# Final stage: attention-output loads paced by the projection counter on the sync queue, and residual, folded-weight and bias loads moved to the GpSimd queue

A Trainium2 kernel in raw Bass, reviewed for correctness before it was run.

## The reference

~~~python
import numpy as np
import jax
import jax.numpy as jnp
def _softmax(x, axis=-1):
    return jax.nn.softmax(x, axis=axis)
def _gelu(x):
    return jax.nn.gelu(x, approximate=True)
def _silu(x):
    return jax.nn.silu(x)
def _sigmoid(x):
    return jax.nn.sigmoid(x)
def _layernorm(x, axis=-1, eps=1e-05):
    m = jnp.mean(x, axis=axis, keepdims=True)
    v = jnp.var(x, axis=axis, keepdims=True)
    return (x - m) / jnp.sqrt(v + eps)
def _scatter_add(tgt, idx, src, axis=0):
    return tgt.at[idx].add(src)
def _segment_sum(src, seg, n):
    return jax.ops.segment_sum(src, seg, n)
kernel_name = 'mk_hybrid_d1_jaxref_r4_beceff'
def setup_inputs(seed: int=0):
    np.random.seed(seed)
    _w = jnp.asarray
    def _L0_attn_a_setup():
        import jax, jax.numpy as jnp
        import numpy as np
        import math
        _OFFSETS = list(range(41)) + [128, 96, 384]
        key = jax.random.key(seed)
        B, T, C, H = (1, 512, 256, 16)
        HD = C // H
        J = len(_OFFSETS)
        k0, k1, k2, k3 = jax.random.split(key, 4)
        x = jax.random.normal(k0, (B, T, C), jnp.float32)
        w_qkv = jax.random.normal(k1, (C, 3 * C), jnp.float32) / math.sqrt(C)
        w_out = jax.random.normal(k2, (C, C), jnp.float32) / math.sqrt(C)
        delta_vals = jnp.log1p(jnp.asarray(_OFFSETS, jnp.float32))
        alphas = jnp.concatenate([jnp.linspace(0.2, 2.0, H - 1) * 1.5, jnp.array([1.0], jnp.float32)])
        pos_bias = -delta_vals[:, None] * alphas[None, :]
        scale_embed = 0.05 * jax.random.normal(k3, (J, HD), jnp.float32)
        if_gain = jnp.ones((H,), jnp.float32)
        return {'x': x, 'w_qkv': w_qkv, 'w_out': w_out, 'pos_bias': pos_bias, 'scale_embed': scale_embed, 'if_gain': if_gain}
    _L0_attn_a_in = _L0_attn_a_setup()
    def _L0_attn_b_setup():
        import jax, jax.numpy as jnp
        import numpy as np
        B, L, D = (2, 512, 256)
        H = 16
        DH = D // H
        def rope_tables(seq_len, dim):
            inv_freq = 1.0 / 10000.0 ** (jnp.arange(0, dim, 2, dtype=jnp.float32) / dim)
            t = jnp.arange(seq_len, dtype=jnp.float32)
            freqs = jnp.outer(t, inv_freq)
            emb = jnp.concatenate([freqs, freqs], -1)
            return (jnp.cos(emb), jnp.sin(emb))
        def rotate_half(x):
            x1, x2 = (x[..., :x.shape[-1] // 2], x[..., x.shape[-1] // 2:])
            return jnp.concatenate([-x2, x1], axis=-1)
        key = jax.random.key(seed)
        k1, k2, k3 = jax.random.split(key, 3)
        x = jax.random.normal(k1, (B, L, D), dtype=jnp.float32)
        Wqkv = jax.random.normal(k2, (D, 3 * D), dtype=jnp.float32) / np.sqrt(D)
        Wo = jax.random.normal(k3, (D, D), dtype=jnp.float32) / np.sqrt(D)
        return {'x': x, 'Wqkv': Wqkv, 'Wo': Wo}
    _L0_attn_b_in = _L0_attn_b_setup()
    def _L0_ffn_setup():
        import jax, jax.numpy as jnp
        import numpy as np
        NUM_GEMMS = 8
        HIDDEN = 256
        INTER = 1024
        key = jax.random.key(seed)
        k_x, k_w1, k_b1, k_w2, k_b2 = jax.random.split(key, 5)
        x = jax.random.normal(k_x, (8, 512, HIDDEN), dtype=jnp.float32)
        s1 = 1.0 / np.sqrt(HIDDEN)
        s2 = 1.0 / np.sqrt(INTER)
        W1 = jax.random.uniform(k_w1, (NUM_GEMMS, INTER, HIDDEN), jnp.float32, -s1, s1)
        b1 = jax.random.uniform(k_b1, (NUM_GEMMS, INTER), jnp.float32, -s1, s1)
        W2 = jax.random.uniform(k_w2, (NUM_GEMMS, HIDDEN, INTER), jnp.float32, -s2, s2)
        b2 = jax.random.uniform(k_b2, (NUM_GEMMS, HIDDEN), jnp.float32, -s2, s2)
        return {'x': x, 'W1': W1, 'b1': b1, 'W2': W2, 'b2': b2}
    _L0_ffn_in = _L0_ffn_setup()
    _d = {'L0_attn_a_x': _L0_attn_a_in['x'], 'L0_attn_a_w_qkv': _L0_attn_a_in['w_qkv'], 'L0_attn_a_w_out': _L0_attn_a_in['w_out'], 'L0_attn_a_pos_bias': _L0_attn_a_in['pos_bias'], 'L0_attn_a_scale_embed': _L0_attn_a_in['scale_embed'], 'L0_attn_a_if_gain': _L0_attn_a_in['if_gain'], 'L0_attn_b_Wqkv': _L0_attn_b_in['Wqkv'], 'L0_attn_b_Wo': _L0_attn_b_in['Wo'], 'L0_ffn_W1': _L0_ffn_in['W1'], 'L0_ffn_b1': _L0_ffn_in['b1'], 'L0_ffn_W2': _L0_ffn_in['W2'], 'L0_ffn_b2': _L0_ffn_in['b2']}
    _x0 = _d['L0_attn_a_x']
    _d['L0_attn_a_x'] = jax.random.normal(jax.random.fold_in(jax.random.key(seed), 1), (2, 2048, 256), dtype=_x0.dtype)
    del _x0
    return _d
def reference(L0_attn_a_x, L0_attn_a_w_qkv, L0_attn_a_w_out, L0_attn_a_pos_bias, L0_attn_a_scale_embed, L0_attn_a_if_gain, L0_attn_b_Wqkv, L0_attn_b_Wo, L0_ffn_W1, L0_ffn_b1, L0_ffn_W2, L0_ffn_b2):
    def _L0_attn_a_ref(x, w_qkv, w_out, pos_bias, scale_embed, if_gain):
        import jax, jax.numpy as jnp
        import numpy as np
        import math
        _OFFSETS = list(range(41)) + [128, 96, 384]
        B, T, C = x.shape
        H = if_gain.shape[0]
        HD = C // H
        deltas = jnp.asarray(_OFFSETS)
        qkv = x @ w_qkv
        q, k, v = jnp.split(qkv, 3, axis=-1)
        q = q.reshape(B, T, H, HD).transpose(0, 2, 1, 3)
        k = k.reshape(B, T, H, HD).transpose(0, 2, 1, 3)
        v = v.reshape(B, T, H, HD).transpose(0, 2, 1, 3)
        idx = jnp.arange(T)[:, None] - deltas[None, :]
        valid = idx >= 0
        idxc = jnp.maximum(idx, 0)
        k_g = k[:, :, idxc]
        v_g = v[:, :, idxc]
        k_mod = k_g * (1.0 + scale_embed)
        scale = 1.0 / math.sqrt(HD)
        scores = jnp.einsum('bhtd,bhtjd->bhtj', q, k_mod) * scale
        scores = scores + pos_bias.T[None, :, None, :]
        scores = jnp.where(valid[None, None], scores, jnp.finfo(scores.dtype).min)
        attn = jax.nn.softmax(scores, axis=-1)
        out = jnp.einsum('bhtj,bhtjd->bhtd', attn, v_g)
        out = out * if_gain[None, :, None, None]
        out = out.transpose(0, 2, 1, 3).reshape(B, T, C)
        return out @ w_out
    def _L0_attn_b_ref(x, Wqkv, Wo):
        import jax, jax.numpy as jnp
        import numpy as np
        B, L, D = (2, 512, 256)
        H = 16
        DH = D // H
        def rope_tables(seq_len, dim):
            inv_freq = 1.0 / 10000.0 ** (jnp.arange(0, dim, 2, dtype=jnp.float32) / dim)
            t = jnp.arange(seq_len, dtype=jnp.float32)
            freqs = jnp.outer(t, inv_freq)
            emb = jnp.concatenate([freqs, freqs], -1)
            return (jnp.cos(emb), jnp.sin(emb))
        def rotate_half(x):
            x1, x2 = (x[..., :x.shape[-1] // 2], x[..., x.shape[-1] // 2:])
            return jnp.concatenate([-x2, x1], axis=-1)
        b, l, d = x.shape
        qkv = (x @ Wqkv).reshape(b, l, 3, H, DH)
        q, k, v = (qkv[:, :, 0], qkv[:, :, 1], qkv[:, :, 2])
        cos, sin = rope_tables(l, DH)
        cos = cos[:, None, :]
        sin = sin[:, None, :]
        q = q * cos + rotate_half(q) * sin
        k = k * cos + rotate_half(k) * sin
        scale = DH ** (-0.5)
        scores = jnp.einsum('bqhd,bkhd->bhqk', q, k) * scale
        attn = jax.nn.softmax(scores, axis=-1)
        out = jnp.einsum('bhqk,bkhd->bqhd', attn, v)
        out = out.reshape(b, l, d)
        return out @ Wo
    def _L0_ffn_ref(x, W1, b1, W2, b2):
        import jax, jax.numpy as jnp
        import numpy as np
        NUM_GEMMS = 8
        HIDDEN = 256
        INTER = 1024
        orig_shape = x.shape
        token_num = int(np.prod(orig_shape[:-1]))
        m = token_num // NUM_GEMMS
        xg = x.reshape(NUM_GEMMS, m, HIDDEN)
        h1 = jnp.einsum('gmh,goh->gmo', xg, W1) + b1[:, None, :]
        h2 = jnp.einsum('gmo,gho->gmh', h1, W2) + b2[:, None, :]
        return h2.reshape(orig_shape)
    x = L0_attn_a_x
    x = x + _L0_attn_a_ref(_layernorm(x, axis=-1), L0_attn_a_w_qkv, L0_attn_a_w_out, L0_attn_a_pos_bias, L0_attn_a_scale_embed, L0_attn_a_if_gain)
    x = x + _L0_ffn_ref(_layernorm(x, axis=-1), L0_ffn_W1, L0_ffn_b1, L0_ffn_W2, L0_ffn_b2)
    x = x + _L0_attn_b_ref(_layernorm(x, axis=-1), L0_attn_b_Wqkv, L0_attn_b_Wo)
    x = x + _L0_ffn_ref(_layernorm(x, axis=-1), L0_ffn_W1, L0_ffn_b1, L0_ffn_W2, L0_ffn_b2)
    return x
_drawn_inputs = setup_inputs
def setup_inputs(seed=0):
    import zlib
    import numpy as np
    out = dict(_drawn_inputs(seed))
    spreads = {'L0_attn_a_if_gain': (1.0, 0.2)}
    factors = {'L0_attn_a_scale_embed': 3.544}
    for name, (base, spread) in spreads.items():
        noise = np.random.default_rng([zlib.crc32(name.encode()), seed]).standard_normal(out[name].shape)
        drawn = base * np.exp(spread * noise) if base else spread * noise
        out[name] = jnp.asarray(drawn.astype(out[name].dtype))
    for name, factor in factors.items():
        out[name] = (out[name] * factor).astype(out[name].dtype)
    return out
~~~

## The kernel before

This version passed the check below.

Parts that the change does not touch are left out, as marked.

~~~python
from contextlib import ExitStack
import numpy as np
import concourse.bass as bass
from concourse import mybir
F32 = mybir.dt.float32
BF16 = mybir.dt.bfloat16
ALU = mybir.AluOpType
ACT = mybir.ActivationFunctionType
AX_X = mybir.AxisListType.X
P = 128
BATCH, T, C = 2, 2048, 256
H, HD = 16, 16
KC = C // P
CH = 512
NCH = T // CH
TILES = CH // P
OFFSETS = list(range(41)) + [128, 96, 384]
J = len(OFFSETS)
NEAR = 41
PAD = 384
GRP, HG = 4, H // 4
SLOT = 32
INTER = 1024
NG = 8
EPS = 1e-5
PARTS = 3
BANK_J = 16
BANKS = [min(BANK_J, J - BANK_J * k) for k in range((J + BANK_J - 1) // BANK_J)]
EBW = 3 * P - 1
Q_STACK = [0, 0, 0, 1, 1, 2]
K_STACK = [0, 1, 2, 0, 1, 0]
KROWS = 6 * HD
PRODUCTS = [(c, bank, r, g) for c in range(KC) for bank in range(len(BANKS)) for r in range(4)
            for g in range(BANKS[bank] // 4)]
POOL_SHARE = 36
ON_POOL = [(k * POOL_SHARE) % len(PRODUCTS) < POOL_SHARE for k in range(len(PRODUCTS))]
N_DVE, N_POOL = ON_POOL.count(False), ON_POOL.count(True)
RING = 4
SUMMED = []
for _unit in range(KC * len(BANKS)):
    _n = sum(1 for c, bank, _, _ in PRODUCTS if c * len(BANKS) + bank <= _unit)
    SUMMED.append((ON_POOL[:_n].count(False), ON_POOL[:_n].count(True)))
END = len(PRODUCTS)
PE_TAIL = ([(2 * i + 1, "y", i) for i in range(KC * HG)]
# ... lines 45 to 49 left out
DVE_TAIL = [(17, "add", 0), (22, "center", 0), (29, "inverse", 0), (33, "normalise", 0), (43, "update", 0),
            (48, "center", 1), (54, "inverse", 1), (58, "normalise", 1), (69, "rope", 0), (78, "rope", 1),
            (END - 1, "rope", 2), (END, "rope", 3)]
ACT_TAIL = [(16, "scores", 0), (24, "square", 0), (28, "root", 0), (32, "scores", 1), (44, "scores", 2),
# ... lines 54 to 58 left out
def fold_ffn(nc, W1, W2T, b1, b2, mt_d, bc_d):
    OC = INTER // P
    with ExitStack() as ctx:
        sb = lambda n, s, d: ctx.enter_context(nc.sbuf_tensor(n, s, d))
        sem = lambda n: ctx.enter_context(nc.semaphore(n))
# ... lines 64 to 69 left out
        ps = ctx.enter_context(nc.psum_tensor("fold_ps", [P, 2, 4, CH], F32))
        loaded = [sem("fold_loaded0"), sem("fold_loaded1")]
        mm_done, evac, stored = sem("fold_mm"), sem("fold_evac"), sem("fold_stored")
        start = sem("fold_start")
        block = ctx.enter_context(nc.Block())
        @block.sync
        def _(sp):
            with sp.Fori(0, NG // 2) as i:
                for s in range(2):
                    g = i * 2 + s
# ... lines 80 to 85 left out
        def _(pe):
            pe.wait_ge(start, 1)
            pe.sem_inc(mm_done, 2)
            with pe.Fori(0, NG // 2) as i:
                for s in range(2):
                    pe.wait_ge(loaded[s], i * 64 + 64)
# ... lines 92 to 101 left out
        def _(dve):
            dve.sem_inc(start, 1)
            dve.sem_inc(evac, 2)
            dve.sem_inc(stored, 64)
            with dve.Fori(0, NG // 2) as i:
                for s in range(2):
                    dve.wait_ge(mm_done, i * 2 + s + 3)
                    dve.wait_ge(stored, i * 64 + 64)
                    dve.tensor_copy(mt[:, s], ps[:, s, 0:KC, 0:C])
                    dve.tensor_tensor(bc[:, s], ps[0:1, s, 2, 0:C], b2s[:, s], ALU.add).then_inc(evac, 1)
        @block.scalar
        def _(act):
            with act.Fori(0, NG // 2) as i:
                for s in range(2):
                    g = i * 2 + s
                    act.wait_ge(evac, i * 2 + s + 3)
                    act.dma_start(mt_d[g + 1].rearrange("(k p) n -> p k n", p=P), mt[:, s]).then_inc(stored, 16)
                    act.dma_start(bc_d[g + 1].unsqueeze(0), bc[:, s]).then_inc(stored, 16)
            act.dma_start(mt_d[0].rearrange("(k p) n -> p k n", p=P), mt[:, 1]).then_inc(stored, 16)
            act.dma_start(bc_d[0].unsqueeze(0), bc[:, 1]).then_inc(stored, 16)
            act.wait_ge(stored, 64 + 32 * NG + 32)
class LayerNorm:
    def __init__(self, sb, sem, PS, ones, spread, eps):
# ... lines 125 to 158 left out
    def back(self, pe, n, banks):
        pe.wait_ge(self.rs_ready, n)
        for q in range(TILES):
            mm = pe.matmul(self.PS[:, banks[0], q * P:(q + 1) * P], self.spread[:, q, :], self.rs[:, :],
                           start=True, stop=True)
        mm.then_inc(self.rs_ps, 1)
    def normalise(self, dve, n, banks):
        dve.wait_ge(self.rs_ps, n)
        dve.tensor_tensor(self.xn[:, :, :], self.xm[:, :, :], self.wide(banks[0]), ALU.mult).then_inc(self.xn_ready, 1)
def local_stage(nc, I, D):
    with ExitStack() as ctx:
        sb = lambda n, s, d: ctx.enter_context(nc.sbuf_tensor(n, s, d))
        sem = lambda n: ctx.enter_context(nc.semaphore(n))
        PS = ctx.enter_context(nc.psum_tensor("PSa", [P, 8, CH], F32))
        TP = PS[:, 3, :].bitcast(BF16).rearrange("p (h t) -> p h t", h=8)
# ... lines 174 to 191 left out
        xh = sb("xh", [P, KC, CH], F32)
        xc = sb("xc", [P, KC, CH], F32)
        cosc = sb("cosc", [P, CH], F32)
        sinc = sb("sinc", [P, CH], F32)
        mtc = sb("mtc", [P, KC, C], F32)
        bcc = sb("bcc", [P, KC], F32)
        qT = sb("qT", [P, KC, CH], F32)
        kT = sb("kT", [P, KC, PAD + T], F32)
# ... lines 200 to 233 left out
        far_step, far_ready, pv_ps, o_sb = sem("far_step"), sem("far_ready"), sem("pv_ps"), sem("o_sb")
        y_ps, ffn_ps, x_updated, dve_step = sem("y_ps"), sem("ffn_ps"), sem("x_updated"), sem("dve_step")
        qkb_ps, qkb_read, rope_cast, rope_rest, qparts_ready = (
            sem("qkb_ps"), sem("qkb_read"), sem("rope_cast"), sem("rope_rest"), sem("qparts_ready"))
# ... lines 238 to 241 left out
        HEAD_BANKS, TAIL_BANKS = (0, 1), (4, 5)
# ... lines 243 to 245 left out
        TAIL_LOADS = 16 * 5
        N_CONST = 12 + 8 + GRP * HG
        @block.sync
        def _(sp):
# ... lines 250 to 275 left out
            def tail_loads(s):
                cols = bass.ds(s * CH, CH)
                sp.wait_ge(x_stored, s * 16)
                sp.dma_start(xc[:, :, :], I["xT"][:, cols].rearrange("(k p) t -> p k t", p=P)).then_inc(tail_ld, 16)
                sp.dma_start(cosc[:, :], I["cosT"][:, cols]).then_inc(tail_ld, 16)
                sp.dma_start(sinc[:, :], I["sinT"][:, cols]).then_inc(tail_ld, 16)
                sp.dma_start(mtc[:, :, :], D["mt_d"][s].rearrange("(k p) n -> p k n", p=P)).then_inc(tail_ld, 16)
                sp.dma_start(bcc[:, :], D["bc_d"][s].rearrange("(k p) -> p k", p=P),
                             allow_slow_non_contiguous=True).then_inc(tail_ld, 16)
            def tail_stores(s):
                cols = bass.ds(s * CH, CH)
                sp.wait_ge(x_updated, s * 2 + 2)
                sp.dma_start(D["x_d"][:, cols].rearrange("(k p) t -> p k t", p=P), xc[:, :, :]).then_inc(x_stored, 16)
                sp.wait_ge(vb_sb, s * 2 + 2)
                sp.dma_start(D["vb_d"][cols, :].rearrange("(k p) n -> p k n", p=P),
                             vb[:, :, :, :].rearrange("p k h d -> p k (h d)")).then_inc(vb_stored, 16)
            with sp.Fori(0, BATCH) as b:
                with sp.Fori(0, NCH) as n:
                    it = b * NCH + n
                    tail_loads(it)
                    sp.wait_ge(v_sb, it * 2 + 2)
                    sp.dma_start(D["v_d"][b, bass.ds(n * CH + PAD, CH), :].rearrange("(k p) n -> p k n", p=P),
                                 vnew[:, :, :, :].rearrange("p k h d -> p k (h d)")).then_inc(v_stored, 16)
                    sp.wait_ge(v_stored, it * 16 + 16)
                    sp.dma_start(v7[:, :, :, :].rearrange("p k h d -> p k (h d)"),
                                 D["v_d"][b, bass.ds(n * CH, CH + PAD), :].rearrange("(k p) n -> p k n", p=P)).then_inc(v_ld, 16)
                    sp.dma_start(v96[:, :, :, :].rearrange("p k h d -> p k (h d)"),
                                 D["v_d"][b, bass.ds(n * CH + PAD - 96, CH), :].rearrange("(k p) n -> p k n", p=P)).then_inc(v_ld, 16)
                    sp.wait_ge(ln.centered, head_ln(it))
                    sp.dma_start(xh[:, :, :], I["xT"][:, bass.ds(it * CH + 2 * CH, CH)]
                                 .rearrange("(k p) t -> p k t", p=P)).then_inc(head_ld, 16)
                    tail_stores(it)
# ... lines 308 to 315 left out
        def _(pool):
# ... lines 317 to 335 left out
            def bias_of(t, tile):
                pool.wait_ge(lg_ready, t * 2)
                for c in range(KC):
                    mask = vmask[:, bass.ds(tile, 1), :].rearrange("p a j -> p (a j)").unsqueeze(2).broadcast_to([P, J, 8])
                    pool.tensor_tensor(bias[:, c], pbias[:, c], mask, ALU.add).then_inc(bias_ready, 1)
            with pool.Fori(0, BATCH) as b:
                with pool.Fori(0, NCH) as n:
                    it = b * NCH + n
                    bias_of(it * TILES, n * TILES)
                    pool.wait_ge(qk_sb, it * 4 + 4)
                    k = 0
                    for m, (c, bank, r, g) in enumerate(PRODUCTS):
                        if ON_POOL[m]:
# ... lines 349 to 351 left out
                            pool.tensor_tensor(prod_p[:, k % RING, :], qT[:, c, :],
                                               kT[:, c, bass.ds(n * CH + (PAD - off), CH)], ALU.mult).then_inc(prod_p_ready, 1)
                            k += 1
                    pool.wait_ge(v_ld, it * 32 + 32)
                    for u in range(TILES):
# ... lines 357 to 362 left out
                        for f, src in enumerate((v7[:, u + 2], v96[:, u], v7[:, u])):
# ... lines 364 to 366 left out
                            if f:
# ... lines 368 to 370 left out
                                pool.wait_ge(far_step, t * 5 + 2 * f + 1)
                        pool.sem_inc(far_ready, 1)
        @block.tensor
        def _(pe):
# ... lines 375 to 393 left out
            def tail(s, step, i):
                if step == "y":
# ... lines 396 to 400 left out
                    if g == HG - 1:
                        mm.then_inc(y_ps, 1)
                elif step == "mean":
                    pe.wait_ge(x_updated, s * 2 + (1 + i))
                    ln.mean(pe, TAIL_BANKS, xc)
                elif step == "var":
                    ln.var(pe, tail_ln(s, i), TAIL_BANKS)
                elif step == "back":
                    ln.back(pe, tail_ln(s, i), TAIL_BANKS)
                elif step == "ffn":
                    if i == 0:
                        pe.wait_ge(xn_ready, tail_ln(s, 0))
                    m, k = i // KC, i % KC
                    mm = pe.matmul(PS[:, 6 + m, :], mtc[:, k, m * P:(m + 1) * P], xn[:, k, :],
                                   start=(k == 0), stop=(k == KC - 1))
                    if k == KC - 1:
# ... lines 417 to 460 left out
            head(0)
            with pe.Fori(0, BATCH) as b:
                with pe.Fori(0, NCH) as n:
                    it = b * NCH + n
                    kd = kp = 0
# ... lines 466 to 489 left out
                    for u in range(TILES):
# ... lines 491 to 498 left out
                        for q in range(6):
# ... lines 500 to 506 left out
                            for tt in range(first, min(first + 32, P if q < 4 else NEAR - 1)):
                                a = (2 * P - 1 - tt) if q < 4 else (P - 1 - tt)
                                mm = pe.matmul(PS[:, 4 + q % 3, (tt - first) * H:(tt - first + 1) * H],
                                               band[:, a:a + P], parts_t[:, :, tt], start=True, stop=True)
                            mm.then_inc(sp_ps, 1)
                        if u == 0:
# ... lines 513 to 524 left out
                        for g in range(HG):
                            for step in range(3):
                                for jh in range(GRP):
                                    h = GRP * g + jh
                                    out = PS[SLOT * jh:SLOT * (jh + 1), 7, g * P:(g + 1) * P]
                                    if step == 0:
                                        pe.matmul(out, v7[:, u + 3, h, :], a0[:, h, :], start=True, stop=False)
                                    elif step == 1:
                                        pe.matmul(out[:, 0:NEAR - 1], v7[:, u + 2, h, :], a1[:, h, :], start=False, stop=False)
                                    else:
                                        mm = pe.matmul(out, far[:, u % 2, h, :], ident[:, :], start=False, stop=True)
                        mm.then_inc(pv_ps, 1)
                        if u == TILES - 1:
# ... lines 538 to 545 left out
        def _(act):
            act.wait_ge(filled, 5)
            QKD = [D["q_d"], D["k_d"]]
            def head_out(h, col, u):
                act.wait_ge(qk_ps, h * 4 + (u + 1))
                dst = qT[:, u, :] if u < 2 else kT[:, u - 2, bass.ds(col, CH)]
                act.copy(dst, PS[:, u % 2, :]).then_inc(qk_sb, 1)
            def head_v_out(h, s):
# ... lines 554 to 561 left out
            def tail(s, step, i):
# ... lines 563 to 571 left out
                elif step == "store":
                    act.wait_ge(qparts_ready, s * 4 + i + 1)
                    dst = QKD[i // 2][:, (i % 2) * P:(i % 2 + 1) * P, bass.ds(s * CH, CH)]
                    act.dma_start(dst.rearrange("s p t -> p s t"), qparts[:, i % 2, :, :]).then_inc(qparts_stored[i % 2], 16)
            def values_out(s):
# ... lines 577 to 603 left out
            for s in range(2):
                head_v_out(0, s)
            with act.Fori(0, BATCH) as b:
                with act.Fori(0, NCH) as n:
                    it = b * NCH + n
                    next_col = act.snap(((n + 1) & (NCH - 1)) * CH + PAD)
# ... lines 610 to 621 left out
                    for u in range(TILES):
# ... lines 623 to 636 left out
                        act.wait_ge(pv_ps, t + 1)
                        act.wait_ge(y_ps, it * 2 + 2)
                        act.copy(oT[:, :, u * P:(u + 1) * P],
                                 PS[:, 7, :].rearrange("p (g t) -> p g t", g=HG)).then_inc(o_sb, 1)
# ... lines 641 to 652 left out
        STEPS = TILES * 4
        @block.vector
        def _(dve):
# ... lines 656 to 661 left out
            def tail(s, step, i):
                if step == "add":
                    dve.wait_ge(tail_ld, s * TAIL_LOADS + TAIL_LOADS)
                    dve.wait_ge(y_ps, s * 2 + 2)
                    dve.tensor_tensor(xc[:, :, :], xc[:, :, :], PS[:, 2:2 + KC, :], ALU.add).then_inc(x_updated, 1)
                elif step == "center":
                    ln.center(dve, tail_ln(s, i), TAIL_BANKS, xc)
                elif step == "inverse":
                    ln.inverse(dve, tail_ln(s, i))
# ... lines 671 to 674 left out
                elif step == "update":
                    dve.wait_ge(ffn_ps, s * 2 + 2)
                    for m in range(KC):
                        last = dve.scalar_tensor_tensor(out=xc[:, m, :], in0=PS[:, 6 + m, :], scalar=bcc[:, m:m + 1],
                                                        in1=xc[:, m, :], op0=ALU.add, op1=ALU.add)
                    last.then_inc(x_updated, 1)
                else:
# ... lines 682 to 689 left out
                    dve.wait_ge(qparts_stored[i % 2], s * 32 + 16 * (i // 2))
                    dve.sem_inc(rope_rest, 1)
                    dve.wait_ge(rope_cast, s * 8 + (2 * i + 1))
                    dve.tensor_tensor(rope_a[:, :], rope_q[:, :], qparts[:, i % 2, 0, :], ALU.subtract).then_inc(rope_rest, 1)
# ... lines 694 to 725 left out
            normalise_head(0)
            with dve.Fori(0, BATCH) as b:
                with dve.Fori(0, NCH) as n:
                    it = b * NCH + n
                    count = [0]
# ... lines 731 to 736 left out
                    for m, (c, bank, r, g) in enumerate(PRODUCTS):
                        if not ON_POOL[m]:
# ... lines 739 to 741 left out
                            dve.tensor_tensor(prod_d[:, k % RING, :], qT[:, c, :],
                                              kT[:, c, bass.ds(n * CH + (PAD - off), CH)], ALU.mult).then_inc(prod_d_ready, 1)
                            k += 1
                        for step, i in steps_at(DVE_TAIL, m):
# ... lines 746 to 770 left out
def full_attention(nc, D):
    KT = T // P
    NGROUP = BATCH * HG
    ITERS = NGROUP * NCH
    MAXU = GRP * TILES * NCH
    PER_STEP = MAXU // KT
    AHEAD = 4
    CARRY = AHEAD * PER_STEP
    QK_LOADS = 16 * 6 * (1 + NCH)
    LOOP = []
# ... lines 781 to 787 left out
    LAST = [[op for op in step if op[0] == "sum"] for step in LOOP]
    FIRST = [[("max", 0, u) for u in range(n * PER_STEP, (n + 1) * PER_STEP)] for n in range(KT)]
# ... lines 790 to 793 left out
    BANKS_OF = sum(map(len, LOOP))
    SKIPPED = (BANKS_OF - sum(map(len, FIRST))) % 3
    BANKS_FIRST = SKIPPED + sum(map(len, FIRST))
    assert BANKS_OF % 3 == 1
    with ExitStack() as ctx:
        sb = lambda n, s, d: ctx.enter_context(nc.sbuf_tensor(n, s, d))
        sem = lambda n: ctx.enter_context(nc.semaphore(n))
        ps_s = ctx.enter_context(nc.psum_tensor("ps_s", [P, 2, 2, CH], F32))
        ps_m = ctx.enter_context(nc.psum_tensor("ps_m", [P, 3, CH], F32))
        ps_o = ctx.enter_context(nc.psum_tensor("ps_o", [P, CH], F32))
# ... lines 804 to 840 left out
        def _(sp):
# ... lines 842 to 846 left out
            first_q(sp, range(1, NCH), q0_ld)
            with sp.Fori(0, BATCH) as b:
                with sp.Fori(0, HG * NCH) as q:
                    sp.wait_ge(nmt_sb, b * (HG * NCH) + q + 1)
                    sp.dma_start(qs[KROWS:KROWS + PARTS, bass.ds(q, 1), :, :].rearrange("a n j t -> a (n j t)"),
                                 nmt[:, :]).then_inc(neg_ld, 16)
        @block.gpsimd
        def _(pool):
# ... lines 855 to 858 left out
            def load_qk(b, g, G):
                rows = bass.ds(g * (GRP * HD), GRP * HD)
                for i in range(6):
                    r = slice(HD * i, HD * (i + 1))
                    pool.dma_start(ks[r, bass.ds(g, 1), :, :].rearrange("p a j t -> p (a j) t"),
                                   D["k_d"][K_STACK[i], rows, bass.ds(b * T + CH, T)].rearrange("(j d) t -> d j t", d=HD)).then_inc(qk_ld, 16)
                    for n in range(NCH):
                        pool.dma_start(qs[r, bass.ds(g * NCH + n, 1), :, :].rearrange("p a j t -> p (a j) t"),
                                       D["q_d"][Q_STACK[i], rows, bass.ds(b * T + (1 + n) * CH, CH)].rearrange("(j d) t -> d j t", d=HD)
                                       ).then_inc(qk_ld, 16)
                pool.wait_ge(qk_ld, G * QK_LOADS)
                pool.sem_inc(qk_ready, 1)
            def load_v(b, g, first, last, loaded):
                pool.dma_start(vg[:, first:last, :, :].rearrange("p k j d -> p k (j d)"),
                               D["vb_d"][bass.ds(b * T + (CH + first * P), (last - first) * P), bass.ds(g * (GRP * SLOT), GRP * SLOT)]
                               .rearrange("(k p) n -> p k n", p=P)).then_inc(loaded, 16)
            def outs(x):
# ... lines 876 to 893 left out
            for g in range(1, 4):
                load_qk(0, g, g)
            with pool.Fori(0, 1) as G:
                group(G, False, True)
            with pool.Fori(1, NGROUP - 3) as G:
                group(G, True, True)
            pool.sem_inc(qk_ready, 1)
            with pool.Fori(NGROUP - 3, NGROUP - 1) as G:
                group(G, False, True)
            with pool.Fori(NGROUP - 1, NGROUP) as G:
                group(G, False, False)
            outs(ITERS + 1)
            pool.wait_ge(o_stored, 16 * (ITERS + 2))
        @block.tensor
        def _(pe):
            pe.wait_ge(const_ld, 48)
            pe.wait_ge(filled, 3)
            pe.sem_inc(pv_done, 1)
            def bank_free(x, u):
                pe.wait_ge(m_read, taken(x) + (u + 1 if u >= 3 else (3, 1, 2)[u]))
            def max_unit(x, u, pos, nq, nslot):
                j, qt, kc = unit_place(u)
                bank_free(x, pos)
                pe.matmul(ps_m[:, pos % 3, :], qs[0:KROWS, bass.ds(nq, 1), j, qt * P:(qt + 1) * P].rearrange("p a t -> p (a t)"),
                          ks[0:KROWS, bass.ds(nslot, 1), j, kc * CH:(kc + 1) * CH].rearrange("p a t -> p (a t)"),
                          start=True, stop=True).then_inc(m_ps, 1)
            def sums(x, pos, part, n=None):
                bank_free(x, pos)
                if part == 0:
                    pe.wait_ge(o_sb, (x if n is None else n) + 1)
                    for q in range(TILES):
                        mm = pe.matmul(ps_m[SLOT * q:SLOT * (q + 1), pos % 3, 0:P], sel[:, :], ou[:, q * P:(q + 1) * P],
                                       start=True, stop=True)
                else:
                    pe.wait_ge(orc_ready, (x if n is None else n) + 1)
                    for q in range(TILES):
                        mm = pe.matmul(ps_m[:, pos % 3, q * P:(q + 1) * P], spread[:, q, :], orc[:, :],
                                       start=True, stop=True)
                mm.then_inc(m_ps, 1)
            def max_rows(x, pos):
# ... lines 934 to 937 left out
            def weigh(kt, ready):
                pe.wait_ge(p_ready, ready)
                for j in range(GRP):
                    mm = pe.matmul(ps_o[SLOT * j:SLOT * (j + 1), :], vg[:, kt, j, :], pr[:, kt % 2, j, :],
                                   start=(kt == 0), stop=(kt == KT - 1), skip_group_check=True)
                mm.then_inc(pv_done, 1)
                return mm
# ... lines 945 to 951 left out
            def iteration(x, plan, q, slot, group, sets, groups):
                pos = 0
                pe.wait_ge(neg_ld, x * 16)
                for kk in range(KT):
# ... lines 956 to 966 left out
                    for pair in range(2):
                        pe.wait_ge(p_ready, x * (2 * KT) + (2 * kk + pair + 1 - 2 * KT))
                        for jj in range(2):
                            j = 2 * pair + jj
                            mm = pe.matmul(ps_s[:, pair, jj, :],
                                           ks[:, bass.ds(slot, 1), j, kk * P:(kk + 1) * P].rearrange("p a t -> p (a t)"),
                                           qs[:, bass.ds(q, 1), j, :].rearrange("p a t -> p (a t)"),
                                           start=True, stop=True)
                        mm.then_inc(s_ps, 1)
                        if len(ops) > 1:
# ... lines 977 to 992 left out
            for j in range(GRP):
                pe.matmul(ps_o[SLOT * j:SLOT * (j + 1), :], vg[:, KT - 1, j, :], pr[:, 1, j, :],
                          start=True, stop=False, skip_group_check=True)
            with pe.Fori(1, ITERS) as x:
                group = [pe.snap((x + d) >> (NCH.bit_length() - 1)) for d in (-1, 0, 1)]
                q = [pe.snap((x + d) & (HG * NCH - 1)) for d in (-1, 0, 1)]
# ... lines 999 to 1005 left out
        def _(act):
            first_k(act, range(3, 6))
            first_q(act, (0,), k0_ld)
            act.wait_ge(filled, 3)
            act.sem_inc(p_ready, 2)
            def take_output(x):
                act.wait_ge(pv_done, x * KT + (2 - KT))
                act.wait_ge(on_ready, x)
                act.copy(ou[:, :], ps_o[:, :]).then_inc(o_sb, 1)
            with act.Fori(0, ITERS) as i:
                for kk in range(KT):
                    act.wait_ge(pv_done, i * KT + (kk + 1))
# ... lines 1018 to 1025 left out
        def _(dve):
            dve.wait_ge(filled, 3)
            dve.sem_inc(m_read, 3 + SKIPPED)
            dve.sem_inc(m_ps, SKIPPED)
            dve.sem_inc(o_sb, 1)
            def max_unit(x, u, pos):
                dve.wait_ge(m_ps, taken(x) + (pos + 1))
                j, qt, kc = unit_place(u)
                return dve.tensor_reduce(mx[:, j * TILES + qt, kc:kc + 1], ps_m[:, pos % 3, :], AX_X, ALU.max).then_inc(m_read, 1)
            def sums(x, pos, part, n=None):
                dve.wait_ge(m_ps, taken(x) + (pos + 1))
                if part == 0:
                    dve.reciprocal(orc[:, :], ps_m[:, pos % 3, 0:P]).then_inc(m_read, 1)
                    dve.wait_ge(m_read, taken(x) + (pos + 4))
                    dve.sem_inc(orc_ready, 1)
                else:
                    n = x if n is None else n
# ... lines 1043 to 1045 left out
                    dve.wait_ge(m_read, taken(x) + (pos + 4))
                    dve.sem_inc(on_ready, 1)
            def max_parts(x, pos):
                NS = 5
                def after(n):
                    dve.wait_ge(nm_step, x * NS + n)
                dve.wait_ge(m_read, taken(x) + (pos + 3))
                dve.tensor_reduce(nm[:, :], mx[:, :, :], AX_X, ALU.max, negate=True).then_inc(nm_step, 1)
                after(1)
                yield
# ... lines 1056 to 1066 left out
                after(5)
                dve.sem_inc(nmp_ready, 1)
            def max_rows(x, pos):
                dve.wait_ge(m_ps, taken(x) + (pos + 1))
# ... lines 1071 to 1073 left out
                dve.wait_ge(m_read, taken(x) + (pos + 4))
                dve.sem_inc(nmt_sb, 1)
            def iteration(x, plan, pos=0):
                steps = iter(())
# ... lines 1078 to 1081 left out
                    elif op[0] == "sum":
                        sums(x, pos, op[1])
                    else:
                        max_rows(x, pos)
                    pos += 1
                    if op[0] == "max" and op[2] == MAXU - 1:
                        steps = max_parts(x, pos)
                        next(steps)
            iteration(0, FIRST, SKIPPED)
            with dve.Fori(1, ITERS) as x:
                iteration(x, LOOP)
            iteration(ITERS, LAST)
            for part in range(2):
                sums(ITERS, 2 + part, part, ITERS + 1)
def final_stage(nc, I, D, out):
    with ExitStack() as ctx:
        sb = lambda n, s, d: ctx.enter_context(nc.sbuf_tensor(n, s, d))
        sem = lambda n: ctx.enter_context(nc.semaphore("f_" + n))
        PS = ctx.enter_context(nc.psum_tensor("PSf", [P, 8, CH], F32))
        ones = sb("f_ones", [P, P], F32)
        spread = sb("f_spread", [P, TILES, P], F32)
        eps = sb("f_eps", [P, 1], F32)
        wo = sb("f_wo", [P, HG, C], F32)
        xc = sb("f_xc", [P, 2, KC, CH], F32)
        oT = sb("f_oT", [P, 2, HG, CH], F32)
        mtc = sb("f_mtc", [P, 2, KC, C], F32)
        bcc = sb("f_bcc", [P, 2, KC], F32)
        filled, const_ld, y_ps, x_added, ffn_ps, x_updated = (
            sem(n) for n in ("filled", "const_ld", "y_ps", "x_added", "ffn_ps", "x_updated"))
        o_ld, rest_ld, stored = ([sem(n + str(s)) for s in range(2)] for n in ("o_ld", "rest_ld", "stored"))
        ln = LayerNorm(lambda n, s, d: sb("f_" + n, s, d), sem, PS, ones, spread, eps)
        BANKS_LN = (4, 5)
        PAIRS = NG // 2
        block = ctx.enter_context(nc.Block())
        @block.sync
        def _(sp):
            sp.wait_ge(filled, 2)
            for j in range(GRP):
                for g in range(HG):
                    sp.dma_start(wo[SLOT * j:SLOT * j + HD, g, :],
                                 I["wo_b"][HD * (GRP * g + j):HD * (GRP * g + j + 1), :]).then_inc(const_ld, 16)
            with sp.Fori(0, BATCH) as b:
                with sp.Fori(0, NCH // 2) as half:
                    for s in range(2):
                        i = b * (NCH // 2) + half
                        it = i * 2 + s
                        sp.wait_ge(stored[s], i * 16 + 16)
                        for g in range(HG):
                            sp.dma_start(oT[:, s, g, :], D["o_d"][b * (HG * NCH) + half * 2 + (2 + g * NCH + s)]).then_inc(o_ld[s], 16)
                        sp.dma_start(xc[:, s], D["x_d"][:, bass.ds(it * CH + CH, CH)]
                                     .rearrange("(k p) t -> p k t", p=P)).then_inc(rest_ld[s], 16)
                        sp.dma_start(mtc[:, s], D["mt_d"][it + 1].rearrange("(k p) n -> p k n", p=P)).then_inc(rest_ld[s], 16)
                        sp.dma_start(bcc[:, s], D["bc_d"][it + 1].rearrange("(k p) -> p k", p=P),
                                     allow_slow_non_contiguous=True).then_inc(rest_ld[s], 16)
            for s in range(2):
                sp.wait_ge(stored[s], 16 * PAIRS + 16)
        @block.gpsimd
        def _(pool):
            pool.memset(wo[:, :, :], 0.0).then_inc(filled, 1)
            pool.memset(eps[:, :], EPS).then_inc(filled, 1)
            pool.memset(ones[:, :], 1.0 / C).then_inc(filled, 1)
            for s in range(2):
                pool.sem_inc(stored[s], 16)
        @block.tensor
        def _(pe):
            def project(i, s, m):
                if m == 0:
                    pe.wait_ge(o_ld[s], i * (16 * HG) + 16 * HG)
                for g in range(HG):
                    mm = pe.matmul(PS[:, 2 * s + m, :], wo[:, g, m * P:(m + 1) * P], oT[:, s, g, :],
                                   start=(g == 0), stop=(g == HG - 1))
                mm.then_inc(y_ps, 1)
            def pair(i, last):
                for s in range(2):
                    n = i * 2 + (s + 1)
                    more = not (last and s == 1)
                    i2 = i if s == 0 else i + 1
                    pe.wait_ge(x_added, n)
                    ln.mean(pe, BANKS_LN, xc[:, s])
                    if more:
                        project(i2, 1 - s, 0)
                    ln.var(pe, n, BANKS_LN)
                    if more:
                        project(i2, 1 - s, 1)
                    ln.back(pe, n, BANKS_LN)
                    pe.wait_ge(ln.xn_ready, n)
                    for m in range(KC):
                        for k in range(KC):
                            mm = pe.matmul(PS[:, 6 + m, :], mtc[:, s, k, m * P:(m + 1) * P], ln.xn[:, k, :],
                                           start=(k == 0), stop=(k == KC - 1))
                        mm.then_inc(ffn_ps, 1)
            pe.wait_ge(filled, 3)
            pe.wait_ge(const_ld, 16 * (GRP * HG + 1))
            for m in range(KC):
                project(0, 0, m)
            with pe.Fori(0, PAIRS - 1) as i:
                pair(i, False)
            pair(PAIRS - 1, True)
        @block.scalar
        def _(act):
            act.dma_start(spread[:, :, :], I["spread"]).then_inc(const_ld, 16)
            act.wait_ge(filled, 3)
            with act.Fori(0, PAIRS) as i:
                for s in range(2):
                    n = i * 2 + (s + 1)
                    ln.square(act, n)
                    ln.root(act, n, BANKS_LN)
                    act.wait_ge(x_updated, n)
                    act.dma_start(out[:, bass.ds(i * (2 * CH) + s * CH, CH)].rearrange("(k p) t -> p k t", p=P),
                                  xc[:, s]).then_inc(stored[s], 16)
        @block.vector
        def _(dve):
            def add(i, s):
                dve.wait_ge(rest_ld[s], i * 48 + 48)
                dve.wait_ge(y_ps, i * 4 + (2 * s + 2))
                dve.tensor_tensor(xc[:, s], xc[:, s], PS[:, 2 * s:2 * s + KC, :], ALU.add).then_inc(x_added, 1)
            def pair(i, last):
                for s in range(2):
                    n = i * 2 + (s + 1)
                    ln.center(dve, n, BANKS_LN, xc[:, s])
                    ln.inverse(dve, n)
                    ln.normalise(dve, n, BANKS_LN)
                    if not (last and s == 1):
                        add(i if s == 0 else i + 1, 1 - s)
                    dve.wait_ge(ffn_ps, i * 4 + (2 * s + 2))
                    for m in range(KC):
                        last_op = dve.scalar_tensor_tensor(out=xc[:, s, m, :], in0=PS[:, 6 + m, :], scalar=bcc[:, s, m:m + 1],
                                                           in1=xc[:, s, m, :], op0=ALU.add, op1=ALU.add)
                    last_op.then_inc(x_updated, 1)
            add(0, 0)
            with dve.Fori(0, PAIRS - 1) as i:
                pair(i, False)
            pair(PAIRS - 1, True)
def build(nc, I, out):
    dram = lambda n, s, d: nc.dram_tensor(n, s, d, kind="Internal").ap()
    D = {
        "mt_d": dram("mt_d", (1 + NG, C, C), F32),
        "bc_d": dram("bc_d", (1 + NG, C), F32),
        "v_d": dram("v_d", (BATCH, PAD + T, H * SLOT), F32),
        "vb_d": dram("vb_d", (CH + BATCH * T, H * SLOT), F32),
        "x_d": dram("x_d", (C, CH + BATCH * T), F32),
        "q_d": dram("q_d", (PARTS, C, CH + BATCH * T), BF16),
        "k_d": dram("k_d", (PARTS, C, CH + BATCH * T), BF16),
        "o_d": dram("o_d", (2 + BATCH * HG * NCH, P, CH), F32),
        "identb": I["identb"],
        "one_rows": I["one_rows"],
        "sel": I["sel"],
        "spread": I["spread"],
    }
    fold_ffn(nc, I["W1"], I["W2T"], I["b1"], I["b2"], D["mt_d"], D["bc_d"])
    local_stage(nc, I, D)
    full_attention(nc, D)
    final_stage(nc, I, D, out)
def constants():
    bf = mybir.dt.np(BF16)
    f = np.float32
    inv = (f(1.0) / f(10000.0) ** (np.arange(0, HD, 2, dtype=f) / f(HD))).astype(f)
    ang = np.outer(np.arange(T, dtype=f), inv).astype(f)
    d = np.arange(P) % HD
    sign = np.where(d < HD // 2, -1.0, 1.0).astype(f)[:, None]
# ... lines 1242 to 1245 left out
    j = np.tile(np.arange(NEAR), PARTS)
# ... lines 1247 to 1258 left out
def kernel(**inputs):
# ... lines 1260 to 1275 left out
    I = {n: nc.dram_tensor("in_" + n, v.shape, mybir.dt.from_np(v.dtype), kind="ExternalInput").ap()
         for n, v in arrays.items()}
    out = nc.dram_tensor("out_T", (C, tokens), F32, kind="ExternalOutput").ap()
# ... lines 1279 to 1282 left out
~~~

## The change

The final stage double-buffers its inputs in two slots. The change lets the attention outputs `oT` for a slot be fetched as soon as the previous projection from that slot has finished, without waiting for that slot's result to be stored. The residual `xc`, the folded matrix `mtc` and the bias `bcc` are still in use until the store, so their loads move to the GpSimd queue and wait on `stored[s]` there. `y_ps` gets a starting credit of 4 so that the first two trips of the `oT` loader pass, and the vector engine's waits shift by the same amount.

~~~diff
--- before.py
+++ after.py
@@ -1123,28 +1123,30 @@
             with sp.Fori(0, BATCH) as b:
                 with sp.Fori(0, NCH // 2) as half:
                     for s in range(2):
                         i = b * (NCH // 2) + half
-                        it = i * 2 + s
-                        sp.wait_ge(stored[s], i * 16 + 16)
+                        sp.wait_ge(y_ps, i * 4 + (2 * s + 2))
                         for g in range(HG):
                             sp.dma_start(oT[:, s, g, :], D["o_d"][b * (HG * NCH) + half * 2 + (2 + g * NCH + s)]).then_inc(o_ld[s], 16)
-                        sp.dma_start(xc[:, s], D["x_d"][:, bass.ds(it * CH + CH, CH)]
-                                     .rearrange("(k p) t -> p k t", p=P)).then_inc(rest_ld[s], 16)
-                        sp.dma_start(mtc[:, s], D["mt_d"][it + 1].rearrange("(k p) n -> p k n", p=P)).then_inc(rest_ld[s], 16)
-                        sp.dma_start(bcc[:, s], D["bc_d"][it + 1].rearrange("(k p) -> p k", p=P),
-                                     allow_slow_non_contiguous=True).then_inc(rest_ld[s], 16)
             for s in range(2):
-                sp.wait_ge(stored[s], 16 * PAIRS + 16)
+                sp.wait_ge(stored[s], 16 * PAIRS)
         @block.gpsimd
         def _(pool):
             pool.memset(wo[:, :, :], 0.0).then_inc(filled, 1)
             pool.memset(eps[:, :], EPS).then_inc(filled, 1)
             pool.memset(ones[:, :], 1.0 / C).then_inc(filled, 1)
-            for s in range(2):
-                pool.sem_inc(stored[s], 16)
+            with pool.Fori(0, PAIRS) as i:
+                for s in range(2):
+                    it = i * 2 + s
+                    pool.wait_ge(stored[s], i * 16)
+                    pool.dma_start(xc[:, s], D["x_d"][:, bass.ds(it * CH + CH, CH)]
+                                   .rearrange("(k p) t -> p k t", p=P)).then_inc(rest_ld[s], 16)
+                    pool.dma_start(mtc[:, s], D["mt_d"][it + 1].rearrange("(k p) n -> p k n", p=P)).then_inc(rest_ld[s], 16)
+                    pool.dma_start(bcc[:, s], D["bc_d"][it + 1].rearrange("(k p) -> p k", p=P),
+                                   allow_slow_non_contiguous=True).then_inc(rest_ld[s], 16)
         @block.tensor
         def _(pe):
+            pe.sem_inc(y_ps, 4)
             def project(i, s, m):
                 if m == 0:
                     pe.wait_ge(o_ld[s], i * (16 * HG) + 16 * HG)
                 for g in range(HG):
@@ -1192,9 +1194,9 @@
         @block.vector
         def _(dve):
             def add(i, s):
                 dve.wait_ge(rest_ld[s], i * 48 + 48)
-                dve.wait_ge(y_ps, i * 4 + (2 * s + 2))
+                dve.wait_ge(y_ps, i * 4 + (2 * s + 6))
                 dve.tensor_tensor(xc[:, s], xc[:, s], PS[:, 2 * s:2 * s + KC, :], ALU.add).then_inc(x_added, 1)
             def pair(i, last):
                 for s in range(2):
                     n = i * 2 + (s + 1)
~~~

## The check

The check is the build for the chip, then a run in the instruction-level simulator with its race detector on. The run must end, and the outputs must be finite and agree with the reference within bounds. The ways it can end:

A. it passes
B. a data race: two accesses to the same memory (SBUF, PSUM or DRAM) that nothing orders, a PSUM bank conflict among them
C. a semaphore race: a wait that different increments can meet, or an increment or clear that is not ordered with a wait and can change what the wait sees
D. deadlock or hang: instructions wait on each other for ever, whether the build finds the cycle, the simulator stops, or the run times out
E. NaN or inf turns up in an output or on the way
F. wrong values: finite, but they differ from the reference by more than the check allows
G. a read of memory that was never written or still holds another tile's data, or an access out of bounds
H. the build refuses the kernel: no space, an operand or instruction that the hardware rules do not allow, or a check of the builder such as low-precision accumulation
I. the chip stops the program with an error

## The review, before the run

**`y_ps` counts (the centre of the change).** Only PE increments it. `pe.sem_inc(y_ps, 4)` comes first in the PE stream, then each `project(i, s, m)` adds 1.
- Projections run in the order (0,0), (0,1), (1,0), (1,1) and so on, each with m = 0, 1. After slot s of pair i the count is 4 + 4i + 2s + 2.
- The vector engine waits for `i * 4 + (2 * s + 6)`, which is exactly that value.
- The loader on sync waits for `i * 4 + (2 * s + 2)`. That is 2 and 4 on pair 0, met by the credit. It is 6 and 8 on pair 1, when (0,0) and (0,1) are finished. In general it means slot s of pair i-1 is complete.
- The last loader wait is 16 and the final count is 20.

All increments come from one engine in order, so no wait can be met by a foreign increment.

**`oT[:, s]`.** Sync writes it and PE reads it in `project`. The matmul that raises `y_ps` for m = 1 is the last reader of the slot, so the new load cannot overtake it. PE waits `o_ld[s] >= i*64 + 64`. The four DMAs of pair i+1 are issued only after PE has passed the pair i wait and finished its matmuls, so increments of two trips never mix.

**`xc`, `mtc`, `bcc`.** GpSimd writes them after `pool.wait_ge(stored[s], i * 16)`.
- With the 16 credit removed, pair 0 waits for 0 and pair 1 for 16, the first store of that slot.
- That store follows `x_updated >= n`. `x_updated` follows the vector engine's last read of `bcc` and PSUM, which follows `ffn_ps` and so PE's reads of `mtc`. All three buffers are free by then.
- Three DMAs add 48 to `rest_ld[s]` per pair, matching `i * 48 + 48`. The next three cannot be issued before the vector engine has passed that wait.
- PE reads `xc` and `mtc` behind `x_added`, as before.

**Closing waits.** Four stores per slot give 64, and sync waits `16 * PAIRS` = 64. Nothing else still relies on the removed credit.

**Trips.** GpSimd runs `PAIRS` = 4; sync runs 2 × 2 = 4 with `i = b * (NCH // 2) + half`. `it = i * 2 + s` covers 0 to 7, so the column and row offsets are unchanged.

**Deadlock.** `add(1, 0)` sits in pair 0, s = 1, and needs GpSimd's second load into slot 0. That load needs `stored[0] >= 16`. ScalarE issues that store after `x_updated >= 1`, which the vector engine produced in s = 0. ScalarE never waits on `stored`. PE's `project(1, 0)` needs only `y_ps >= 6`, already reached. No cycle.

**PSUM.** `project` still writes banks 2s and 2s+1. The write for pair i+1, slot 0 follows PE's wait `x_added >= 2i+2`, which implies `add(i, 0)` has read them. The change alters no bank order.

**DRAM from a different queue.** GpSimd now reads `x_d`, `mt_d` and `bc_d`, written in earlier blocks by other queues. `full_attention` already has GpSimd read `q_d` and `k_d` that ScalarE's queue stored, so the block boundary, behind the earlier blocks' closing waits on their stores, provides this order.

**Early increment.** `pe.sem_inc` runs before `pe.wait_ge(filled, 3)`. ScalarE's first instruction in this block is already an unguarded DMA with `then_inc(const_ld, 16)`, so increments at block entry are accepted.

**Build.** Dynamic DRAM offsets on GpSimd DMAs are already used in `load_qk`. No load casts or transposes. The `bcc` load makes 256 four-byte runs and keeps `allow_slow_non_contiguous=True`. Its size is far from a descriptor limit.

**Numerics.** The arithmetic is unchanged.

**Least trusted place:** the `y_ps` credit at the head of the PE stream, together with its two consumers. The numbers agree on every trip.

A 0.89, B 0.03, C 0.03, D 0.02, E 0.003, F 0.007, G 0.005, H 0.01, I 0.005

Forecast: A

## The result

The version passed the check.

## Which parts matter

Each of these was run through the same check:

- the change without its part at lines 1127 to 1137 (from `it = i * 2 + s`) of the kernel before: deadlocked ("DeadlockException: Deadlock detected! / simulate(): machine quiescent with 41 timeline(s) still parked — deadlock: /   core 0 I-7231: parked on DeviceAcquire { device: Engine { engine: PE, component: WAIT_STAGE }, role: OTHER, parts: DeviceParts { mask: 65535, mode: 0 } }")
- the change without its part at lines 1143 to 1147 (from `for s in range(2):`) of the kernel before: deadlocked ("DeadlockException: Deadlock detected! / simulate(): machine quiescent with 40 timeline(s) still parked — deadlock: /   core 0 I-7143: parked on DeviceAcquire { device: Engine { engine: PE, component: WAIT_STAGE }, role: OTHER, parts: DeviceParts { mask: 65535, mode: 0 } }")
- the change without its part at lines 1196 to 1196 (from `dve.wait_ge(y_ps, i * 4 + (2 * s + 2))`) of the kernel before: read memory that it had not written, or went out of bounds ("RuntimeError: Attempt to read data for psum tensor PSf (id: 6) accessed memory that's potentially conflicting with /   - ps_s (line 801, ")

## Why

The change replaces one pacing signal with two. `oT` is now paced by the end of the projection that read it, and `xc`, `mtc` and `bcc` by the end of the store. The passing run and the three partial runs agree with this reading.

**The `y_ps` credit and its two users.** `pe.sem_inc(y_ps, 4)` comes first in the PE stream, and each `project` adds 1 per `m`. After slot `s` of pair `i` the count is `4 + 4i + 2s + 2`.
- The vector engine waits for `i * 4 + (2 * s + 6)`, the same number.
- The loader waits for `i * 4 + (2 * s + 2)`, which is the end of the same slot one pair earlier, or the credit on pair 0.

The run with the old vector wait shows the tie between the two. `add(0, 0)` then waits for 2, the credit of 4 already meets it, and it can read banks of `PSf` that this stage has not yet written. The tool stopped with "Attempt to read data for psum tensor PSf", naming a conflict with `ps_s`.

**The first fill of `oT`.** The run without lines 1143 to 1147 has no `y_ps` credit and no GpSimd loads; it keeps the old `stored` credit. Sync's `y_ps >= 2` stands before its first `oT` load, and PE's `o_ld[0] >= 64` stands before its first `y_ps` increment. Each waits for the other. In that run nobody raises `rest_ld` either, so the vector engine would also wait for ever. The run does not separate the two causes.

**The removed `stored` credit.** The run without lines 1127 to 1137 restores `sp.wait_ge(stored[s], i * 16 + 16)` while GpSimd no longer adds 16. Sync's wait stands before the first `oT` load, and PE's wait on `o_ld[0]` stands before its first projection. The vector engine's `add(0, 0)` follows that projection, and ScalarE's first store follows `x_updated >= 1`. Sync waits for ScalarE, ScalarE for the vector engine, the vector engine for PE, and PE for sync. The new GpSimd wait is `i * 16`, so pair 0 passes at 0. The closing `16 * PAIRS` matches the four stores per slot.

**Reuse of `oT[:, s]`.** The increment sits on the last matmul of `m == 1`, the last reader of the slot. The Trainium skill's page "TensorE: Matmul & The Clock Gate" says matmuls finish in program order, so this increment covers the earlier reads. A wait lower by one would let the load start while `m == 1` still reads. Not run.

**Reuse of `xc`, `mtc`, `bcc`.** `pool.wait_ge(stored[s], i * 16)` follows the store. The store follows `x_updated`, and that follows the reads of `bcc` and, through `ffn_ps`, of `mtc`. The next store of a slot needs that slot's next loads, which need the previous store. So two stores of one slot are never in flight on one `stored[s]`. This is the hazard that "DMA: Bandwidth & Descriptors" in the Trainium skill describes for DMAs sharing a semaphore.

**PSUM.** The next projection into a slot follows PE's wait on `x_added`, which implies that the earlier `add` has read its banks.

**Not settled.** No run moved the loader's or GpSimd's threshold by one, and no time was measured. The deadlock texts name PE's wait stage but not which wait it was.

## On a chip

The pass leaves open how the loads behave now that their descriptors are generated by GpSimd: the Trainium skill's "SBUF — State Buffer" says vector work holding the shared port pair can delay descriptor generation, which would cost time, not correctness. Whether the new pacing is faster on a chip rests on nothing shown.

## The review in hindsight

The forecast was right. The deciding step was the count "After slot s of pair i the count is 4 + 4i + 2s + 2", set against both waits on `y_ps`. The runs bear it out: the old vector wait reads PSUM too early, and a run without the credit, which also lacks the GpSimd loads, deadlocks. The review also checked that nothing else relied on the removed `stored` credit, and the run with the old sync waits shows that such a leftover would have deadlocked.

One sentence is loose: "PE's `project(1, 0)` needs only `y_ps >= 6`, already reached." `project` waits on `o_ld[0]`. It is sync's `oT` load that waits for `y_ps >= 6`. PE also passes `pe.wait_ge(x_added, n)` with `n` = 2 before that projection, and this rests on `add(0, 1)` in the vector engine's s = 0 trip. The conclusion of no cycle still holds.

## What to carry to other kernels

When a semaphore gets a starting credit because a new waiter needs one, recompute every other wait on it: an unshifted consumer can be met by the credit and read before the producer has written. When a credit is removed, search for every wait that counted on it, closing waits included, because one left behind can deadlock on the first trip. When loads that shared one pacing signal are split, find the last reader of each buffer and check that its own new signal comes after that reader.
